# Four-layer conditional residual kernel in hand-synchronised Bass: mixed linear layer, argmax-expert gated MLP, top-2 MoE and LoRA layer, with split fp32r matmuls and layers 0 and 1 interleaved by row

A Trainium2 kernel in raw Bass, reviewed for correctness before it was run.

## The reference

~~~python
import numpy as np
import jax
import jax.numpy as jnp
def _softmax(x, axis=-1):
    return jax.nn.softmax(x, axis=axis)
def _gelu(x):
    return jax.nn.gelu(x, approximate=True)
def _silu(x):
    return jax.nn.silu(x)
def _sigmoid(x):
    return jax.nn.sigmoid(x)
def _layernorm(x, axis=-1, eps=1e-05):
    m = jnp.mean(x, axis=axis, keepdims=True)
    v = jnp.var(x, axis=axis, keepdims=True)
    return (x - m) / jnp.sqrt(v + eps)
def _scatter_add(tgt, idx, src, axis=0):
    return tgt.at[idx].add(src)
def _segment_sum(src, seg, n):
    return jax.ops.segment_sum(src, seg, n)
kernel_name = 'mk_cond_resid_d4_seqx_r4_8db887'
def setup_inputs(seed: int=0):
    np.random.seed(seed)
    _w = jnp.asarray
    def _rec_inputs():
        import jax
        import jax.numpy as jnp
        _rk = jax.random.key(seed)
        x = 7.22e-05 + 1 * jax.random.normal(jax.random.fold_in(_rk, 1), (4, 512, 256), jnp.float32)
        _lenS = 512 - jax.random.randint(jax.random.fold_in(_rk, 7), (4,), 0, max(1, 512 // 4) + 1, jnp.int32)
        _lenS2 = 512 - jax.random.randint(jax.random.fold_in(_rk, 8), (4,), 0, max(1, 512 // 4) + 1, jnp.int32)
        cond_8 = jax.random.uniform(jax.random.fold_in(_rk, 11), (4, 8), jnp.float32, 0.0, 0.999837)
        return (x, cond_8)
    x, cond_8 = _rec_inputs()
    def _L0_cond_setup():
        import jax, jax.numpy as jnp
        import numpy as np
        key = jax.random.key(seed)
        k1, k2, k3, k4, k5 = jax.random.split(key, 5)
        B, N, T, O, G = (32, 64, 256, 256, 8)
        x = jax.random.normal(k1, (B, N, T), dtype=jnp.float32)
        y = jax.random.uniform(k2, (B, G), dtype=jnp.float32)
        weight = jax.random.normal(k3, (G, O, T), dtype=jnp.float32) * (1.0 / np.sqrt(T))
        mask = jax.random.uniform(k4, (O, T), dtype=jnp.float32)
        bias = jax.random.normal(k5, (O,), dtype=jnp.float32)
        return {'x': x, 'y': y, 'weight': weight, 'mask': mask, 'bias': bias}
    _L0_cond_all = _L0_cond_setup()
    _L0_cond_in = {k: v for k, v in _L0_cond_all.items() if k in ('weight', 'mask', 'bias')}
    del _L0_cond_all
    def _L1_cond_setup():
        import jax, jax.numpy as jnp
        import numpy as np
        B, S, D = (16, 512, 256)
        E, H = (8, 512)
        key = jax.random.key(seed)
        ks = jax.random.split(key, 8)
        scale = 0.02
        x = jax.random.normal(ks[0], (B, S, D), dtype=jnp.float32)
        opcode_onehot = jax.random.uniform(ks[1], (B, E), dtype=jnp.float32)
        W_up = jax.random.normal(ks[2], (E, H, D), dtype=jnp.float32) * scale
        b_up = jnp.zeros((E, H), dtype=jnp.float32)
        W_gate = jax.random.normal(ks[3], (E, H, D), dtype=jnp.float32) * scale
        b_gate = jnp.zeros((E, H), dtype=jnp.float32)
        W_down = jax.random.normal(ks[4], (E, D, H), dtype=jnp.float32) * scale
        b_down = jnp.zeros((E, D), dtype=jnp.float32)
        return {'x': x, 'opcode_onehot': opcode_onehot, 'W_up': W_up, 'b_up': b_up, 'W_gate': W_gate, 'b_gate': b_gate, 'W_down': W_down, 'b_down': b_down}
    _L1_cond_all = _L1_cond_setup()
    _L1_cond_in = {k: v for k, v in _L1_cond_all.items() if k in ('W_up', 'b_up', 'W_gate', 'b_gate', 'W_down', 'b_down')}
    del _L1_cond_all
    def _L2_cond_setup():
        import jax, jax.numpy as jnp
        import numpy as np
        TOP_K = 2
        NUM_MOE_LAYERS = 12
        def _gemma_mlp(x, gate_w, up_w, down_w):
            g = jnp.einsum('bsh,hi->bsi', x, gate_w)
            u = jnp.einsum('bsh,hi->bsi', x, up_w)
            return jnp.einsum('bsi,ih->bsh', jax.nn.gelu(g, approximate=True) * u, down_w)
        key = jax.random.key(seed)
        ks = jax.random.split(key, 8)
        B, S, H, I, E = (32, 64, 256, 1024, 8)
        std = 0.02
        return {'x': jax.random.normal(ks[0], (B, S, H), jnp.float32), 'router_logits': jax.random.normal(ks[1], (B, E), jnp.float32), 'skill_gate': jax.random.normal(ks[2], (E, H, I), jnp.float32) * std, 'skill_up': jax.random.normal(ks[3], (E, H, I), jnp.float32) * std, 'skill_down': jax.random.normal(ks[4], (E, I, H), jnp.float32) * std, 'shared_gate': jax.random.normal(ks[5], (H, I), jnp.float32) * std, 'shared_up': jax.random.normal(ks[6], (H, I), jnp.float32) * std, 'shared_down': jax.random.normal(ks[7], (I, H), jnp.float32) * std}
    _L2_cond_all = _L2_cond_setup()
    _L2_cond_in = {k: v for k, v in _L2_cond_all.items() if k in ('skill_gate', 'skill_up', 'skill_down', 'shared_gate', 'shared_up', 'shared_down')}
    del _L2_cond_all
    def _L3_cond_setup():
        import jax, jax.numpy as jnp
        import numpy as np
        R = 16
        ALPHA = 32.0
        SCALING = ALPHA / R
        key = jax.random.key(seed)
        ks = jax.random.split(key, 6)
        B, T, C, O, E = (16, 375, 256, 256, 8)
        x = jax.random.normal(ks[0], (B, T, C), dtype=jnp.float32)
        w = jax.random.uniform(ks[1], (B, E), dtype=jnp.float32)
        W_base = jax.random.normal(ks[2], (O, C), dtype=jnp.float32) * 0.02
        b_base = jax.random.normal(ks[3], (O,), dtype=jnp.float32) * 0.02
        As = jax.random.normal(ks[4], (E, R, C), dtype=jnp.float32) * 0.02
        Bs = jax.random.normal(ks[5], (E, O, R), dtype=jnp.float32) * 0.02
        return {'x': x, 'w': w, 'W_base': W_base, 'b_base': b_base, 'As': As, 'Bs': Bs}
    _L3_cond_all = _L3_cond_setup()
    _L3_cond_in = {k: v for k, v in _L3_cond_all.items() if k in ('W_base', 'b_base', 'As', 'Bs')}
    del _L3_cond_all
    return {'x': x, 'cond_8': cond_8, 'L0_cond_weight': _L0_cond_in['weight'], 'L0_cond_mask': _L0_cond_in['mask'], 'L0_cond_bias': _L0_cond_in['bias'], 'L1_cond_W_up': _L1_cond_in['W_up'], 'L1_cond_b_up': _L1_cond_in['b_up'], 'L1_cond_W_gate': _L1_cond_in['W_gate'], 'L1_cond_b_gate': _L1_cond_in['b_gate'], 'L1_cond_W_down': _L1_cond_in['W_down'], 'L1_cond_b_down': _L1_cond_in['b_down'], 'L2_cond_skill_gate': _L2_cond_in['skill_gate'], 'L2_cond_skill_up': _L2_cond_in['skill_up'], 'L2_cond_skill_down': _L2_cond_in['skill_down'], 'L2_cond_shared_gate': _L2_cond_in['shared_gate'], 'L2_cond_shared_up': _L2_cond_in['shared_up'], 'L2_cond_shared_down': _L2_cond_in['shared_down'], 'L3_cond_W_base': _L3_cond_in['W_base'], 'L3_cond_b_base': _L3_cond_in['b_base'], 'L3_cond_As': _L3_cond_in['As'], 'L3_cond_Bs': _L3_cond_in['Bs']}
def reference(x, cond_8, L0_cond_weight, L0_cond_mask, L0_cond_bias, L1_cond_W_up, L1_cond_b_up, L1_cond_W_gate, L1_cond_b_gate, L1_cond_W_down, L1_cond_b_down, L2_cond_skill_gate, L2_cond_skill_up, L2_cond_skill_down, L2_cond_shared_gate, L2_cond_shared_up, L2_cond_shared_down, L3_cond_W_base, L3_cond_b_base, L3_cond_As, L3_cond_Bs):
    import jax
    import jax.numpy as jnp
    def _L0_cond_ref(x, y, weight, mask, bias):
        import jax, jax.numpy as jnp
        import numpy as np
        masked_w = weight * mask[None, :, :]
        w_bot = jnp.einsum('bg,got->bot', y, masked_w)
        return jnp.einsum('bnt,bot->bno', x, w_bot) + bias
    def _L1_cond_ref(x, opcode_onehot, W_up, b_up, W_gate, b_gate, W_down, b_down):
        import jax, jax.numpy as jnp
        import numpy as np
        B, S, D = (16, 512, 256)
        E, H = (8, 512)
        expert = jnp.argmax(opcode_onehot, axis=-1)
        wu, bu = (W_up[expert], b_up[expert])
        wg, bg = (W_gate[expert], b_gate[expert])
        wd, bd = (W_down[expert], b_down[expert])
        up = jnp.einsum('bsd,bhd->bsh', x, wu) + bu[:, None, :]
        gate = jnp.einsum('bsd,bhd->bsh', x, wg) + bg[:, None, :]
        hidden = jax.nn.silu(up) * gate
        out = jnp.einsum('bsh,bdh->bsd', hidden, wd) + bd[:, None, :]
        return out
    def _L2_cond_ref(x, router_logits, skill_gate, skill_up, skill_down, shared_gate, shared_up, shared_down):
        import jax, jax.numpy as jnp
        import numpy as np
        TOP_K = 2
        NUM_MOE_LAYERS = 12
        def _gemma_mlp(x, gate_w, up_w, down_w):
            g = jnp.einsum('bsh,hi->bsi', x, gate_w)
            u = jnp.einsum('bsh,hi->bsi', x, up_w)
            return jnp.einsum('bsi,ih->bsh', jax.nn.gelu(g, approximate=True) * u, down_w)
        B = x.shape[0]
        E = skill_gate.shape[0]
        rw = jax.nn.softmax(router_logits.astype(jnp.float32), axis=-1)
        w, sel = jax.lax.top_k(rw, TOP_K)
        w = w / w.sum(axis=-1, keepdims=True)
        w = w.astype(x.dtype)
        scale = 1.0 / NUM_MOE_LAYERS
        w = scale * w + (1.0 - scale) * jax.lax.stop_gradient(w)
        dense_w = jnp.zeros((B, E), x.dtype).at[jnp.arange(B)[:, None], sel].add(w)
        def step(acc, params):
            g, u, d, we = params
            return (acc + we[:, None, None] * _gemma_mlp(x, g, u, d), None)
        out, _ = jax.lax.scan(step, jnp.zeros_like(x), (skill_gate, skill_up, skill_down, dense_w.T))
        out = out + _gemma_mlp(x, shared_gate, shared_up, shared_down)
        return out
    def _L3_cond_ref(x, w, W_base, b_base, As, Bs):
        import jax, jax.numpy as jnp
        import numpy as np
        R = 16
        ALPHA = 32.0
        SCALING = ALPHA / R
        out = jnp.einsum('btc,oc->bto', x, W_base) + b_base
        h = jnp.einsum('btc,erc->bter', x, As)
        lora = jnp.einsum('bter,eor,be->bto', h, Bs, w)
        return out + lora * SCALING
    x = x + _L0_cond_ref(x, cond_8, L0_cond_weight, L0_cond_mask, L0_cond_bias)
    x = x + _L1_cond_ref(x, cond_8, L1_cond_W_up, L1_cond_b_up, L1_cond_W_gate, L1_cond_b_gate, L1_cond_W_down, L1_cond_b_down)
    x = x + _L2_cond_ref(x, cond_8, L2_cond_skill_gate, L2_cond_skill_up, L2_cond_skill_down, L2_cond_shared_gate, L2_cond_shared_up, L2_cond_shared_down)
    x = x + _L3_cond_ref(x, cond_8, L3_cond_W_base, L3_cond_b_base, L3_cond_As, L3_cond_Bs)
    return x
_drawn_inputs = setup_inputs
def setup_inputs(seed=0):
    import zlib
    import numpy as np
    out = dict(_drawn_inputs(seed))
    spreads = {'L1_cond_b_up': (0.0, 0.8), 'L1_cond_b_gate': (0.0, 0.8), 'L1_cond_b_down': (0.0, 0.1)}
    factors = {'L3_cond_b_base': 5.68}
    for name, (base, spread) in spreads.items():
        noise = np.random.default_rng([zlib.crc32(name.encode()), seed]).standard_normal(out[name].shape)
        drawn = base * np.exp(spread * noise) if base else spread * noise
        out[name] = jnp.asarray(drawn.astype(out[name].dtype))
    for name, factor in factors.items():
        out[name] = (out[name] * factor).astype(out[name].dtype)
    return out
~~~

## The kernel

A first version; none has passed the check yet.

The kernel runs all four residual layers on one core with `x` kept in SBUF. Apart from the lora matmuls, each matmul operand is split into a rounded float32r part and its remainder, so that three fast products stand in for one fp32 product. Layer 0 of row b+1 is computed while layer 1 of row b runs, and the weight tiles of layers 1 and 2 stream through one eight-slot ring chosen by the routed expert. Every hand-over between engines uses a semaphore that only grows, and most of the twelve layer-2 units run in per-engine `Fori` loops.

~~~python
from contextlib import ExitStack
import numpy as np
import concourse.bass as bass
from concourse import mybir
F32 = mybir.dt.float32
F32R = mybir.dt.float32r
I32 = mybir.dt.int32
ALU = mybir.AluOpType
ACT = mybir.ActivationFunctionType
AX = mybir.AxisListType
P = 128
B, T, D = 4, 512, 256
E = 8
CB = D // P
H1, H2 = 512, 1024
TILES1, TILES2 = H1 // P, H2 // P
UNITS2 = 3
WT = 3 * D
DOWN0 = 2 * D
N1 = B * TILES1
NUNITS = B * UNITS2
RAW = 8
SPLIT = 4
AHEAD = 2
RANK = 16
LORA_SCALE = 32.0 / RANK
MOE_SCALE = 1.0 / 12
GPAIR = 2
ROUTE_OFF = -3.0e38
C_COND, C_REP, C_B0, C_B3, C_REV, NCOLS = 0, 32, 36, 38, 40, 48
BU, BG, BD, NB1 = 0, TILES1, 2 * TILES1, 2 * TILES1 + CB
def build(nc, x_d, cols_d, w0_d, mask_d, w1_d, b1_d, w2_d, base_d, lora_a_d, lora_b_d, out_d):
    ctx = ExitStack()
    with ctx:
        def sb(name, shape, dt=F32):
            return ctx.enter_context(nc.sbuf_tensor(name, shape, dt))
        def psum(name, shape):
            return ctx.enter_context(nc.psum_tensor(name, shape, F32))
        def sem(name):
            return ctx.enter_context(nc.semaphore(name))
        x = sb("x", [P, B, CB, T])
        x_hi = sb("x_hi", [P, B * CB * T], F32R)
        x_lo = sb("x_lo", [P, B * CB * T], F32R)
        act = sb("act", [P, 2, T])
        hid = sb("hid", [P, 2, T])
        hid_hi = sb("hid_hi", [P, 2, T], F32R)
        hid_lo = sb("hid_lo", [P, 2, T], F32R)
        raw = sb("raw", [P, RAW, WT])
        w_hi = sb("w_hi", [P, SPLIT, WT], F32R)
        w_lo = sb("w_lo", [P, SPLIT, WT], F32R)
        w0 = sb("w0", [P, E, CB * D])
        mask = sb("mask", [P, CB * D])
        w0_sum = sb("w0_sum", [P, B, CB * D])
        w0_term = sb("w0_term", [P, CB * D])
        w0_masked = sb("w0_masked", [P, CB * D])
        w0_hi = sb("w0_hi", [P, CB * D], F32R)
        w0_lo = sb("w0_lo", [P, CB * D], F32R)
        base = sb("base", [P, CB * D])
        lora_a = sb("lora_a", [P, D])
        lora_b = sb("lora_b", [P, D])
        lora_bw = sb("lora_bw", [P, 2, D])
        w3 = sb("w3", [P, 2, CB * D])
        w3_hi = sb("w3_hi", [P, B, CB * D], F32R)
        w3_lo = sb("w3_lo", [P, B, CB * D], F32R)
        cols = sb("cols", [P, NCOLS])
        b1 = sb("b1", [P, B, NB1])
        r_eq = sb("r_eq", [P, B, E])
        r_rank = sb("r_rank", [P, B, E])
        r_one = sb("r_one", [P, 2, B, E])
        r_cond2 = sb("r_cond2", [P, B, E])
        r_exp = sb("r_exp", [P, B, E])
        r_prob = sb("r_prob", [P, B, E])
        r_max = sb("r_max", [P, 2, B])
        r_pick = sb("r_pick", [P, 2, B])
        r_sum = sb("r_sum", [P, B])
        r_inv = sb("r_inv", [P, B])
        r_two = sb("r_two", [P, 2, B])
        r_tot = sb("r_tot", [P, B])
        r_w = sb("r_w", [P, B, UNITS2])
        r_w12 = sb("r_w12", [P, B, UNITS2])
        unit_w = sb("unit_w", [P, B, UNITS2])
        expert_f = sb("expert_f", [P, B, UNITS2])
        expert = sb("expert", [P, NUNITS], I32)
        act_ps = psum("act_ps", [P, 2, T])
        lin_ps = psum("lin_ps", [P, 2, T])
        acc_ps = psum("acc_ps", [P, CB, T])
        aux_ps = psum("aux_ps", [P, CB, T])
        cols_in = sem("cols_in")
        x_in = [sem(f"x_in{b}") for b in range(B)]
        w0_in = [sem(f"w0_in{g}") for g in range(E // GPAIR)]
        mask_in = sem("mask_in")
        b1_in = [sem(f"b1_in{b}") for b in range(B)]
        l3_in = sem("l3_in")
        raw_in = [sem(f"raw_in{s}") for s in range(RAW)]
        out_stored = sem("out_stored")
        route = sem("route")
        route_exp = sem("route_exp")
        expert_ready = sem("expert_ready")
        unit_w_ready = sem("unit_w_ready")
        w0_step = sem("w0_step")
        w0_pool = sem("w0_pool")
        w0_summed = sem("w0_summed")
        w0_masked_ready = sem("w0_masked_ready")
        w0_hi_ready = sem("w0_hi_ready")
        w0_lo_ready = sem("w0_lo_ready")
        l0_done = sem("l0_done")
        l0_added = sem("l0_added")
        x0_hi_ready = sem("x0_hi_ready")
        x0_lo_ready = sem("x0_lo_ready")
        x_hi_ready = sem("x_hi_ready")
        x_lo_ready = sem("x_lo_ready")
        w_hi_ready = sem("w_hi_ready")
        w_lo_ready = sem("w_lo_ready")
        act_done = sem("act_done")
        lin_done = sem("lin_done")
        act_ready = sem("act_ready")
        hid_ready = sem("hid_ready")
        hid_hi_ready = sem("hid_hi_ready")
        hid_lo_ready = sem("hid_lo_ready")
        down_done = sem("down_done")
        unit_added = sem("unit_added")
        lora_bw_ready = sem("lora_bw_ready")
        lora_done = sem("lora_done")
        w3_ready = sem("w3_ready")
        w3_hi_ready = sem("w3_hi_ready")
        w3_lo_ready = sem("w3_lo_ready")
        l3_done = sem("l3_done")
        l3_added = sem("l3_added")
        def x_part(t, b, c):
            if isinstance(b, int):
                return t[:, (b * CB + c) * T:(b * CB + c + 1) * T]
            return t[:, bass.ds(b * (CB * T) + c * T, T)]
        def x_row(t, b):
            if isinstance(b, int):
                return t[:, b * CB * T:(b + 1) * CB * T]
            return t[:, bass.ds(b * (CB * T), CB * T)]
        x_flat = x[:, :, :, :].rearrange("p b c t -> p (b c t)")
        def cond(b, e):
            return cols[:, C_COND + b * E + e:C_COND + b * E + e + 1]
        def tile2(k, i):
            return k * TILES2 + (N1 + i)
        L3_BANKS = [aux_ps, None, None, acc_ps]
        def l3_bank(b, m):
            if b in (1, 2):
                return (act_ps if m == 0 else lin_ps)[:, b - 1, :]
            return L3_BANKS[b][:, m, :]
        block = ctx.enter_context(nc.Block())
        @block.sync
        def _(sp):
            def load_tile(n, j, src):
                if not isinstance(n, int) or n >= RAW:
                    sp.wait_ge(w_hi_ready, n - (RAW - 1))
                    sp.wait_ge(w_lo_ready, n - (RAW - 1))
                sp.dma_start(raw[:, j, :], src).then_inc(raw_in[j], 16)
            sp.dma_start(cols[:, :], cols_d).then_inc(cols_in, 16)
            sp.dma_start(x_row(x_flat, 0), x_d[0]).then_inc(x_in[0], 16)
            for g in range(0, E, GPAIR):
                sp.dma_start(w0[:, g:g + GPAIR, :], w0_d[:, g:g + GPAIR, :]).then_inc(w0_in[g // GPAIR], 16)
            sp.dma_start(mask[:, :], mask_d).then_inc(mask_in, 16)
            sp.wait_ge(expert_ready, 1)
            for b in range(B):
                e = sp.value_load(expert[0:1, b * UNITS2:b * UNITS2 + 1], min_val=0, max_val=E - 1)
                sp.dma_start(b1[:, b, :], b1_d[bass.ds(e, 1), :, :].rearrange("a p n -> (a p) n")).then_inc(b1_in[b], 16)
                for i in range(TILES1):
                    n = b * TILES1 + i
                    load_tile(n, n % RAW, w1_d[bass.ds(e, 1), i, :, :].rearrange("a p n -> (a p) n"))
                    if n in (1, 3, 5):
                        r = (n + 1) // 2
                        sp.dma_start(x_row(x_flat, r), x_d[r]).then_inc(x_in[r], 16)
            with sp.Fori(0, NUNITS) as k:
                e = sp.value_load(expert[0:1, bass.ds(k, 1)], min_val=0, max_val=E)
                for i in range(TILES2):
                    load_tile(tile2(k, i), i, w2_d[bass.ds(e, 1), i, :, :].rearrange("a p n -> (a p) n"))
            sp.dma_start(base[:, :], base_d).then_inc(l3_in, 16)
            sp.dma_start(lora_a[:, :], lora_a_d).then_inc(l3_in, 16)
            sp.dma_start(lora_b[:, :], lora_b_d).then_inc(l3_in, 16)
            for b in range(B):
                for m in range(CB):
                    sp.wait_ge(l3_added, b * CB + m + 1)
                    sp.dma_start(out_d[b, :, m, :], x[:, b, m, :]).then_inc(out_stored, 16)
            sp.wait_ge(out_stored, 16 * B * CB)
        @block.tensor
        def _(pe):
            def product(out, hi, lo, cols_of, mov_hi, mov_lo, first, last, done=None):
                n = len(cols_of)
                for q, c in enumerate(cols_of):
                    pe.matmul(out, hi[:, c:c + P], mov_hi[q], start=first and q == 0, stop=False)
                    pe.matmul(out, hi[:, c:c + P], mov_lo[q], start=False, stop=False)
                    mm = pe.matmul(out, lo[:, c:c + P], mov_hi[q], start=False, stop=last and q == n - 1)
                if done is not None:
                    mm.then_inc(done, 1)
            def up(n, j, xh, xl):
                hi, lo = w_hi[:, j % SPLIT, :], w_lo[:, j % SPLIT, :]
                pe.wait_ge(w_hi_ready, n + 1)
                pe.wait_ge(w_lo_ready, n + 1)
                if not isinstance(n, int) or n >= 2:
                    pe.wait_ge(act_ready, n - 1)
                product(act_ps[:, j % 2, :], hi, lo, [c * P for c in range(CB)], xh, xl, True, True, act_done)
                if not isinstance(n, int) or n >= 2:
                    pe.wait_ge(hid_ready, n - 1)
                product(lin_ps[:, j % 2, :], hi, lo, [D + c * P for c in range(CB)], xh, xl, True, True, lin_done)
            def down(n, j, first, last, unit):
                pe.wait_ge(hid_lo_ready, n + 1)
                if first and not (isinstance(unit, int) and unit == 0):
                    pe.wait_ge(unit_added, unit)
                hi, lo = w_hi[:, j % SPLIT, :], w_lo[:, j % SPLIT, :]
                for m in range(CB):
                    product(acc_ps[:, m, :], hi, lo, [DOWN0 + m * P], [hid_hi[:, j % 2, :]], [hid_lo[:, j % 2, :]],
                            first, last, down_done if m == CB - 1 else None)
            def x_parts(b):
                return [x_part(x_hi, b, c) for c in range(CB)], [x_part(x_lo, b, c) for c in range(CB)]
            def layer0(b):
                pe.wait_ge(x0_hi_ready, b + 1)
                pe.wait_ge(x0_lo_ready, b + 1)
                pe.wait_ge(w0_hi_ready, b + 1)
                pe.wait_ge(w0_lo_ready, b + 1)
                if b >= 1:
                    pe.wait_ge(l0_added, b)
                xh, xl = x_parts(b)
                for m in range(CB):
                    product(aux_ps[:, m, :], w0_hi[:, :], w0_lo[:, :], [c * D + m * P for c in range(CB)],
                            xh, xl, True, True, l0_done if m == CB - 1 else None)
            def lora(b):
                if b == 0:
                    pe.wait_ge(l3_in, 48)
                    pe.wait_ge(l0_added, B)
                else:
                    pe.wait_ge(w3_ready, b)
                pe.wait_ge(lora_bw_ready, b + 1)
                for c in range(CB):
                    mm = pe.matmul(aux_ps[:, 0, c * D:(c + 1) * D], lora_a[:, c * P:(c + 1) * P],
                                   lora_bw[:, b % 2, :], start=True, stop=True)
                mm.then_inc(lora_done, 1)
            def layer3(b):
                pe.wait_ge(x_hi_ready, 2 * B + b + 1)
                pe.wait_ge(x_lo_ready, 2 * B + b + 1)
                pe.wait_ge(w3_hi_ready, b + 1)
                pe.wait_ge(w3_lo_ready, b + 1)
                if b == B - 1:
                    pe.wait_ge(unit_added, B + NUNITS)
                xh, xl = x_parts(b)
                for m in range(CB):
                    product(l3_bank(b, m), w3_hi[:, b, :], w3_lo[:, b, :], [c * D + m * P for c in range(CB)],
                            xh, xl, True, True, l3_done)
            layer0(0)
            for n in range(N1):
                b, i = divmod(n, TILES1)
                if i == 0:
                    pe.wait_ge(x_hi_ready, b + 1)
                    pe.wait_ge(x_lo_ready, b + 1)
                up(n, n % RAW, *x_parts(b))
                if n >= 1:
                    down(n - 1, (n - 1) % RAW, (n - 1) % TILES1 == 0, i == 0, (n - 1) // TILES1)
                if i == 1 and b + 1 < B:
                    layer0(b + 1)
            def unit2(k, row, last=False):
                pe.wait_ge(x_hi_ready, row + (B + 1))
                pe.wait_ge(x_lo_ready, row + (B + 1))
                xh, xl = x_parts(row)
                for i in range(TILES2):
                    up(tile2(k, i), i, xh, xl)
                    down(tile2(k, i - 1), (i - 1) % RAW, i == 1, i == 0, k + B)
                    if last and 1 <= i <= B:
                        lora(i - 1)
            with pe.Fori(0, NUNITS - 1) as k:
                unit2(k, pe.snap(k // UNITS2))
            unit2(NUNITS - 1, B - 1, last=True)
            layer3(0)
            down(tile2(NUNITS, -1), RAW - 1, False, True, None)
            for b in range(1, B):
                layer3(b)
        @block.scalar
        def _(act_e):
            def split_weights(n, j):
                act_e.wait_ge(raw_in[j], 16 * (n // RAW + 1) if isinstance(n, int) else n * 2 + (16 - 2 * j))
                if not isinstance(n, int) or n >= SPLIT:
                    act_e.wait_ge(down_done, n - (SPLIT - 1))
                act_e.activation(w_hi[:, j % SPLIT, :], raw[:, j, :], ACT.Copy).then_inc(w_hi_ready, 1)
            def activate(n, j, func, bias):
                act_e.wait_ge(act_done, n + 1)
                if not isinstance(n, int) or n >= 2:
                    act_e.wait_ge(hid_ready, n - 1)
                act_e.activation(act[:, j % 2, :], act_ps[:, j % 2, :], func, bias=bias).then_inc(act_ready, 1)
            def split_hidden(n, j):
                act_e.wait_ge(hid_ready, n + 1)
                if not isinstance(n, int) or n >= 2:
                    act_e.wait_ge(down_done, n - 1)
                act_e.activation(hid_hi[:, j % 2, :], hid[:, j % 2, :], ACT.Copy).then_inc(hid_hi_ready, 1)
            def split_x(b, ready):
                act_e.activation(x_row(x_hi, b), x_row(x_flat, b), ACT.Copy).then_inc(ready, 1)
            def split_w0(b):
                act_e.wait_ge(w0_masked_ready, b + 1)
                if b >= 1:
                    act_e.wait_ge(l0_done, b)
                act_e.activation(w0_hi[:, :], w0_masked[:, :], ACT.Copy).then_inc(w0_hi_ready, 1)
            act_e.wait_ge(route, 3)
            act_e.activation(r_exp[:, :, :], r_prob[:, :, :], ACT.Exp).then_inc(route_exp, 1)
            act_e.wait_ge(x_in[0], 16)
            split_x(0, x0_hi_ready)
            split_weights(0, 0)
            split_w0(0)
            split_weights(1, 1)
            act_e.wait_ge(l0_added, 1)
            split_x(0, x_hi_ready)
            for n in range(N1):
                b, i = divmod(n, TILES1)
                if i == 0:
                    act_e.wait_ge(b1_in[b], 16)
                activate(n, n % RAW, ACT.Silu, b1[:, b, BU + i:BU + i + 1])
                split_weights(n + AHEAD, (n + AHEAD) % RAW)
                split_hidden(n, n % RAW)
                if i == 0 and b + 1 < B:
                    split_w0(b + 1)
                    act_e.wait_ge(x_in[b + 1], 16)
                    split_x(b + 1, x0_hi_ready)
                if i == 1 and b >= 1:
                    act_e.wait_ge(unit_added, b)
                    split_x(b - 1, x_hi_ready)
                if i == 2 and b + 1 < B:
                    act_e.wait_ge(l0_added, b + 2)
                    split_x(b + 1, x_hi_ready)
            def unit2(k, first=False, last=False):
                for i in range(TILES2):
                    n = tile2(k, i)
                    activate(n, i, ACT.Gelu_apprx_tanh, 0.0)
                    if not last or i + AHEAD < TILES2:
                        split_weights(tile2(k, i + AHEAD), (i + AHEAD) % RAW)
                    split_hidden(n, i)
                    if first and i == 1:
                        act_e.wait_ge(unit_added, B)
                        split_x(B - 1, x_hi_ready)
                    if last and 2 <= i < 2 + B:
                        act_e.wait_ge(w3_ready, i - 1)
                        act_e.activation(w3_hi[:, i - 2, :], w3[:, i % 2, :], ACT.Copy).then_inc(w3_hi_ready, 1)
                    if last and 3 <= i < 2 + B:
                        split_x(i - 3, x_hi_ready)
            unit2(0, first=True)
            with act_e.Fori(1, NUNITS - 1) as k:
                unit2(k)
            unit2(NUNITS - 1, last=True)
            act_e.wait_ge(unit_added, B + NUNITS)
            split_x(B - 1, x_hi_ready)
        @block.vector
        def _(dve):
            step = [0]
            def routed(ins):
                step[0] += 1
                ins.then_inc(route, 1)
                dve.wait_ge(route, step[0])
            c8 = cols[:, C_COND:C_COND + B * E].rearrange("p (b e) -> p b e", b=B)
            rev = cols[:, C_REV:C_REV + E].rearrange("p (a e) -> p a e", a=1).to_broadcast([P, B, E])
            def each(t):
                return t.rearrange("p (b a) -> p b a", a=1).to_broadcast([P, B, E])
            def pick(q, values):
                if q:
                    routed(dve.tensor_reduce(r_max[:, q, :], values, AX.X, ALU.max))
                routed(dve.tensor_tensor(r_eq[:, :, :], values, each(r_max[:, q, :]), ALU.is_ge))
                routed(dve.tensor_tensor(r_rank[:, :, :], r_eq[:, :, :], rev, ALU.mult))
                routed(dve.tensor_reduce(r_pick[:, q, :], r_rank[:, :, :], AX.X, ALU.max))
                routed(dve.tensor_tensor(r_one[:, q, :, :], rev, each(r_pick[:, q, :]), ALU.is_equal))
            def routing():
                dve.wait_ge(cols_in, 16)
                routed(dve.memset(expert_f[:, :, :], float(E)))
                routed(dve.tensor_reduce(r_max[:, 0, :], c8, AX.X, ALU.max))
                routed(dve.tensor_tensor(r_prob[:, :, :], c8, each(r_max[:, 0, :]), ALU.subtract))
                pick(0, c8)
                routed(dve.scalar_tensor_tensor(out=r_cond2[:, :, :].rearrange("p b e -> p (b e)"),
                                                in0=r_one[:, 0, :, :].rearrange("p b e -> p (b e)"), scalar=ROUTE_OFF,
                                                in1=cols[:, C_COND:C_COND + B * E], op0=ALU.mult, op1=ALU.add))
                pick(1, r_cond2[:, :, :])
                for q in range(2):
                    routed(dve.tensor_scalar(expert_f[:, :, q], r_pick[:, q, :], -1.0, float(E), ALU.mult, ALU.add))
                dve.tensor_copy(expert[:, :], expert_f[:, :, :].rearrange("p b u -> p (b u)")).then_inc(expert_ready, 1)
            def routing_weights():
                dve.wait_ge(route_exp, 1)
                routed(dve.tensor_reduce(r_sum[:, :], r_exp[:, :, :], AX.X, ALU.add))
                routed(dve.reciprocal(r_inv[:, :], r_sum[:, :]))
                routed(dve.tensor_tensor(r_prob[:, :, :], r_exp[:, :, :], each(r_inv[:, :]), ALU.mult))
                routed(dve.memset(unit_w[:, :, :], 1.0))
                for q in range(2):
                    routed(dve.tensor_tensor(r_rank[:, :, :], r_prob[:, :, :], r_one[:, q, :, :], ALU.mult))
                    routed(dve.tensor_reduce(r_two[:, q, :], r_rank[:, :, :], AX.X, ALU.add))
                routed(dve.tensor_tensor(r_tot[:, :], r_two[:, 0, :], r_two[:, 1, :], ALU.add))
                routed(dve.reciprocal(r_inv[:, :], r_tot[:, :]))
                for q in range(2):
                    routed(dve.tensor_tensor(r_w[:, :, q], r_two[:, q, :], r_inv[:, :], ALU.mult))
                    routed(dve.tensor_scalar(r_w12[:, :, q], r_w[:, :, q], MOE_SCALE, None, ALU.mult))
                    last = dve.scalar_tensor_tensor(out=unit_w[:, :, q], in0=r_w[:, :, q], scalar=1.0 - MOE_SCALE,
                                                    in1=r_w12[:, :, q], op0=ALU.mult, op1=ALU.add)
                last.then_inc(unit_w_ready, 1)
                dve.wait_ge(unit_w_ready, 1)
            sums = [0]
            def sum_w0(rows, gs):
                for g in gs:
                    dve.wait_ge(w0_in[g // GPAIR], 16)
                    if g >= 1:
                        dve.wait_ge(w0_step, sums[0])
                    for b in rows:
                        if g == 0:
                            ins = dve.tensor_scalar(w0_sum[:, b, :], w0[:, g, :], cond(b, g), None, ALU.mult)
                        else:
                            ins = dve.scalar_tensor_tensor(out=w0_sum[:, b, :], in0=w0[:, g, :], scalar=cond(b, g),
                                                           in1=w0_sum[:, b, :], op0=ALU.mult, op1=ALU.add)
                        sums[0] += 1
                        ins.then_inc(w0_step, 1)
            def split_w0(b):
                dve.wait_ge(w0_hi_ready, b + 1)
                dve.tensor_tensor(w0_lo[:, :], w0_masked[:, :], w0_hi[:, :].bitcast(F32),
                                  ALU.subtract).then_inc(w0_lo_ready, 1)
            def split_weights(n, j, part, parts=2):
                a, z = part * WT // parts, (part + 1) * WT // parts
                if part == 0:
                    dve.wait_ge(w_hi_ready, n + 1)
                ins = dve.tensor_tensor(w_lo[:, j % SPLIT, a:z], raw[:, j, a:z],
                                        w_hi[:, j % SPLIT, a:z].bitcast(F32), ALU.subtract)
                if part == parts - 1:
                    ins.then_inc(w_lo_ready, 1)
            def hidden(n, j, bias):
                dve.wait_ge(act_ready, n + 1)
                dve.wait_ge(lin_done, n + 1)
                if bias is None:
                    ins = dve.tensor_tensor(hid[:, j % 2, :], lin_ps[:, j % 2, :], act[:, j % 2, :], ALU.mult)
                else:
                    ins = dve.scalar_tensor_tensor(out=hid[:, j % 2, :], in0=lin_ps[:, j % 2, :], scalar=bias,
                                                   in1=act[:, j % 2, :], op0=ALU.add, op1=ALU.mult)
                ins.then_inc(hid_ready, 1)
            def split_hidden(n, j):
                dve.wait_ge(hid_hi_ready, n + 1)
                dve.tensor_tensor(hid_lo[:, j % 2, :], hid[:, j % 2, :], hid_hi[:, j % 2, :].bitcast(F32),
                                  ALU.subtract).then_inc(hid_lo_ready, 1)
            def split_x(b, hi_ready, count, ready):
                dve.wait_ge(hi_ready, count)
                dve.tensor_tensor(x_row(x_lo, b), x_row(x_flat, b), x_row(x_hi, b).bitcast(F32),
                                  ALU.subtract).then_inc(ready, 1)
            def add_l0(b):
                dve.wait_ge(l0_done, b + 1)
                for m in range(CB):
                    ins = dve.scalar_tensor_tensor(out=x[:, b, m, :], in0=aux_ps[:, m, :],
                                                   scalar=cols[:, C_B0 + m:C_B0 + m + 1], in1=x[:, b, m, :],
                                                   op0=ALU.add, op1=ALU.add)
                ins.then_inc(l0_added, 1)
            def add_l1(b):
                dve.wait_ge(down_done, (b + 1) * TILES1)
                for m in range(CB):
                    ins = dve.scalar_tensor_tensor(out=x[:, b, m, :], in0=acc_ps[:, m, :],
                                                   scalar=b1[:, b, BD + m:BD + m + 1], in1=x[:, b, m, :],
                                                   op0=ALU.add, op1=ALU.add)
                ins.then_inc(unit_added, 1)
            def add_l2(k, row):
                dve.wait_ge(down_done, tile2(k, TILES2))
                uw = unit_w[:, :, :].rearrange("p b u -> p (b u)")
                w = uw[:, k:k + 1] if isinstance(k, int) else uw[:, bass.ds(k, 1)]
                ins = dve.scalar_tensor_tensor(out=x_row(x_flat, row), in0=acc_ps[:, :, :].rearrange("p c t -> p (c t)"),
                                               scalar=w, in1=x_row(x_flat, row), op0=ALU.mult, op1=ALU.add)
                ins.then_inc(unit_added, 1)
            def add_l3(b):
                for m in range(CB):
                    dve.wait_ge(l3_done, b * CB + m + 1)
                    dve.scalar_tensor_tensor(out=x[:, b, m, :], in0=l3_bank(b, m),
                                             scalar=cols[:, C_B3 + m:C_B3 + m + 1], in1=x[:, b, m, :],
                                             op0=ALU.add, op1=ALU.add).then_inc(l3_added, 1)
            routing()
            routing_weights()
            sum_w0([0, 1], range(E))
            dve.wait_ge(mask_in, 16)
            dve.wait_ge(w0_step, sums[0])
            dve.tensor_tensor(w0_masked[:, :], w0_sum[:, 0, :], mask[:, :], ALU.mult).then_inc(w0_masked_ready, 1)
            sum_w0([2], range(1))
            split_w0(0)
            split_weights(0, 0, 0, 1)
            sum_w0([2], range(1, 4))
            add_l0(0)
            split_weights(1, 1, 0, 1)
            split_x(0, x_hi_ready, 1, x_lo_ready)
            dve.wait_ge(w0_step, sums[0])
            dve.engine_nop().then_inc(w0_summed, 1)
            for n in range(N1):
                b, i = divmod(n, TILES1)
                if i == 0:
                    dve.wait_ge(b1_in[b], 16)
                hidden(n, n % RAW, b1[:, b, BG + i:BG + i + 1])
                split_weights(n + AHEAD, (n + AHEAD) % RAW, 0)
                split_hidden(n, n % RAW)
                split_weights(n + AHEAD, (n + AHEAD) % RAW, 1)
                if i == 0 and b + 1 < B:
                    split_w0(b + 1)
                if b == 0 and i in (1, 2):
                    sum_w0([2], range(2 * i + 2, 2 * i + 4))
                if b == 0 and i == 3:
                    dve.wait_ge(w0_step, sums[0])
                    dve.engine_nop().then_inc(w0_summed, 1)
                if i == 0 and b >= 1:
                    add_l1(b - 1)
                if i == 1 and b >= 1:
                    split_x(b - 1, x_hi_ready, 2 * b + 1, x_lo_ready)
                if i == 2 and b + 1 < B:
                    add_l0(b + 1)
                if i == 3 and b + 1 < B:
                    split_x(b + 1, x_hi_ready, 2 * b + 2, x_lo_ready)
            def unit2(k, row, first=False, last=False):
                for i in range(TILES2):
                    n = tile2(k, i)
                    ahead = not last or i + AHEAD < TILES2
                    hidden(n, i, None)
                    if ahead:
                        split_weights(tile2(k, i + AHEAD), (i + AHEAD) % RAW, 0)
                    split_hidden(n, i)
                    if ahead:
                        split_weights(tile2(k, i + AHEAD), (i + AHEAD) % RAW, 1)
                    if i == 0:
                        if first:
                            add_l1(B - 1)
                        else:
                            add_l2(k - 1, row)
                    if first and i == 1:
                        split_x(B - 1, x_hi_ready, 2 * B, x_lo_ready)
                    if last and i < B:
                        if i == 0:
                            dve.wait_ge(l3_in, 48)
                        if i >= 2:
                            dve.wait_ge(lora_done, i - 1)
                        dve.tensor_scalar(lora_bw[:, i % 2, :], lora_b[:, :], cols[:, C_REP + i:C_REP + i + 1],
                                          LORA_SCALE, ALU.mult, ALU.mult).then_inc(lora_bw_ready, 1)
                    if last and 2 <= i < 2 + B:
                        b = i - 2
                        dve.wait_ge(lora_done, b + 1)
                        if b >= 2:
                            dve.wait_ge(w3_hi_ready, b - 1)
                        dve.tensor_tensor(w3[:, i % 2, :], aux_ps[:, 0, :], base[:, :], ALU.add).then_inc(w3_ready, 1)
                    if last and 3 <= i < 3 + B:
                        b = i - 3
                        dve.wait_ge(w3_hi_ready, b + 1)
                        dve.tensor_tensor(w3_lo[:, b, :], w3[:, b % 2, :], w3_hi[:, b, :].bitcast(F32),
                                          ALU.subtract).then_inc(w3_lo_ready, 1)
                    if last and 4 <= i < 3 + B:
                        split_x(i - 4, x_hi_ready, 2 * B + i - 3, x_lo_ready)
            unit2(0, None, first=True)
            with dve.Fori(1, NUNITS - 1) as k:
                unit2(k, dve.snap((k - 1) // UNITS2))
            unit2(NUNITS - 1, B - 1, last=True)
            dve.wait_ge(w3_hi_ready, B)
            add_l2(NUNITS - 1, B - 1)
            add_l3(0)
            split_x(B - 1, x_hi_ready, 3 * B, x_lo_ready)
            for b in range(1, B):
                add_l3(b)
        @block.gpsimd
        def _(pool):
            def split_x(b):
                pool.wait_ge(x0_hi_ready, b + 1)
                pool.tensor_tensor(x_row(x_lo, b), x_row(x_flat, b), x_row(x_hi, b).bitcast(F32),
                                   ALU.subtract).then_inc(x0_lo_ready, 1)
            def mask_w0(b):
                pool.wait_ge(w0_lo_ready, b)
                pool.tensor_tensor(w0_masked[:, :], w0_sum[:, b, :], mask[:, :],
                                   ALU.mult).then_inc(w0_masked_ready, 1)
            split_x(0)
            pool.wait_ge(mask_in, 16)
            pool.wait_ge(w0_summed, 1)
            mask_w0(1)
            split_x(1)
            b, done = B - 1, 0
            for g in range(E):
                pool.wait_ge(w0_in[g // GPAIR], 16)
                if g == 0:
                    pool.wait_ge(cols_in, 16)
                dst = w0_sum[:, b, :] if g == 0 else w0_term[:, :]
                pool.tensor_scalar(dst, w0[:, g, :], cond(b, g), None, ALU.mult).then_inc(w0_pool, 1)
                done += 1
                pool.wait_ge(w0_pool, done)
                if g >= 1:
                    pool.tensor_tensor(w0_sum[:, b, :], w0_sum[:, b, :], w0_term[:, :], ALU.add).then_inc(w0_pool, 1)
                    done += 1
                    pool.wait_ge(w0_pool, done)
                if g == 4:
                    pool.wait_ge(w0_summed, 2)
                    mask_w0(2)
                    split_x(2)
            mask_w0(3)
            split_x(3)
def kernel(x, cond_8, L0_cond_weight, L0_cond_mask, L0_cond_bias, L1_cond_W_up, L1_cond_b_up, L1_cond_W_gate,
           L1_cond_b_gate, L1_cond_W_down, L1_cond_b_down, L2_cond_skill_gate, L2_cond_skill_up, L2_cond_skill_down,
           L2_cond_shared_gate, L2_cond_shared_up, L2_cond_shared_down, L3_cond_W_base, L3_cond_b_base, L3_cond_As,
           L3_cond_Bs):
    import concourse.bacc as bacc
    from concourse.bass_utils import run_bass_kernel_spmd
    def arr(a):
        return np.asarray(a)
    def in_blocks(a):
        a = np.swapaxes(arr(a), -1, -2)
        a = a.reshape(*a.shape[:-2], CB, P, a.shape[-1])
        return np.swapaxes(a, -3, -2)
    def tiles(a, lin, down):
        n, _, h = a.shape
        both = [w.reshape(n, CB, P, h // P, P).transpose(0, 3, 2, 1, 4).reshape(n, h // P, P, D) for w in (a, lin)]
        return np.concatenate([*both, down.reshape(n, h // P, P, D)], axis=-1)
    def swap(a):
        return np.swapaxes(arr(a), -1, -2)
    def with_shared(skill, shared):
        return np.concatenate([arr(skill), arr(shared)[None]], axis=0)
    cond = arr(cond_8)
    cols = np.zeros((P, NCOLS), np.float32)
    cols[:, C_COND:C_COND + B * E] = cond.reshape(1, B * E)
    cols[:, C_REP:C_REP + B] = np.repeat(cond.T, RANK, axis=0)
    cols[:, C_B0:C_B0 + CB] = arr(L0_cond_bias).reshape(CB, P).T
    cols[:, C_B3:C_B3 + CB] = arr(L3_cond_b_base).reshape(CB, P).T
    cols[:, C_REV:C_REV + E] = np.arange(E, 0, -1, dtype=np.float32)
    b1 = np.concatenate([arr(L1_cond_b_up).reshape(E, TILES1, P), arr(L1_cond_b_gate).reshape(E, TILES1, P),
                         arr(L1_cond_b_down).reshape(E, CB, P)], axis=1).transpose(0, 2, 1)
    arrays = {
        "x_in": arr(x).reshape(B, T, CB, P).transpose(0, 3, 2, 1),
        "cols_in": cols,
        "w0_in": in_blocks(L0_cond_weight).transpose(1, 0, 2, 3).reshape(P, E, CB * D),
        "mask_in": in_blocks(L0_cond_mask).reshape(P, CB * D),
        "w1_in": tiles(swap(L1_cond_W_up), swap(L1_cond_W_gate), swap(L1_cond_W_down)),
        "b1_in": b1,
        "w2_in": tiles(with_shared(L2_cond_skill_gate, L2_cond_shared_gate),
                       with_shared(L2_cond_skill_up, L2_cond_shared_up),
                       with_shared(L2_cond_skill_down, L2_cond_shared_down)),
        "base_in": in_blocks(L3_cond_W_base).reshape(P, CB * D),
        "lora_a_in": arr(L3_cond_As).reshape(E * RANK, D),
        "lora_b_in": swap(L3_cond_Bs).reshape(E * RANK, D),
    }
    arrays = {name: np.ascontiguousarray(a) for name, a in arrays.items()}
    nc = bacc.Bacc("TRN2", target_bir_lowering=False, num_devices=1)
    args = [nc.dram_tensor(name, a.shape, F32, kind="ExternalInput").ap() for name, a in arrays.items()]
    out = nc.dram_tensor("out", (B, P, CB, T), F32, kind="ExternalOutput").ap()
    build(nc, *args, out)
    r = run_bass_kernel_spmd(nc, [arrays], core_ids=[0])
    return r.results[0]["out"].transpose(0, 3, 2, 1).reshape(B, T, D)
~~~

## The check

The check is the build for the chip, then a run in the instruction-level simulator with its race detector on. The run must end, and the outputs must be finite and agree with the reference within bounds. The ways it can end:

A. it passes
B. a data race: two accesses to the same memory (SBUF, PSUM or DRAM) that nothing orders, a PSUM bank conflict among them
C. a semaphore race: a wait that different increments can meet, or an increment or clear that is not ordered with a wait and can change what the wait sees
D. deadlock or hang: instructions wait on each other for ever, whether the build finds the cycle, the simulator stops, or the run times out
E. NaN or inf turns up in an output or on the way
F. wrong values: finite, but they differ from the reference by more than the check allows
G. a read of memory that was never written or still holds another tile's data, or an access out of bounds
H. the build refuses the kernel: no space, an operand or instruction that the hardware rules do not allow, or a check of the builder such as low-precision accumulation
I. the chip stops the program with an error

## The review, before the run

**Space and layout.** SBUF comes to about 174 KiB per partition. PSUM is exactly eight banks in four tensors. `tiles`, `in_blocks` and the `b1` packing match the slices taken from them. `E - r_pick` gives the lowest index among ties, as argmax and top_k do.

**Weight ring.** `load_tile` waits for `n - (RAW - 1)` on both split semaphores, so tile n-8 has been consumed. The register form `n * 2 + (16 - 2 * j)` equals 16*(n//8+1). `w_hi` reuse waits for `down_done` at n-3, which is tile n-4. Safe.

**PSUM.** `act_ps` and `lin_ps` are rewritten only after `act_ready` and `hid_ready` reach n-1. `acc_ps` is guarded by `unit_added`, and `aux_ps` by `l0_added`, then `w3_ready`. The Trainium skill's PSUM page says that two engines on one bank and quadrant collide; these waits keep them apart. The two lora groups share a bank with `start=True`, but neither accumulates afterwards.

**Layer 0 weights.** The chain `w0_masked_ready`, `w0_hi_ready`, `w0_lo_ready`, `l0_done` orders every reuse. `w0_masked_ready` has two producers, but the Pool engine first waits on `w0_lo_ready`. `w0_summed` covers rows 1 and 2.

**Shared DMA semaphores.** `l3_in` and `out_stored` are only waited on at their full totals.

**Deadlock.** A trace of the prologue and n = 0 to 8 finds a producer for every wait.

**x split counts, the least trusted place.** `x_hi_ready` counts two interleaved kinds of split. ACT issues them as follows:

- prologue: row 0 after layer 0, count 1
- b=0, i=2: row 1 after layer 0, count 2
- b=1, i=1: row 0 after layer 1, count 3
- b=1, i=2: row 2 after layer 0, count 4
- b=2, i=1: row 1 after layer 1, count 5
- b=2, i=2: row 3 after layer 0, count 6
- then 7 and 8 for rows 2 and 3 after layer 1

DVE agrees: its `split_x` calls wait for `2 * b + 1` and `2 * b + 2`, and `x_lo_ready` follows the same sequence. Layer 1 of rows 0 to 3 therefore needs counts 1, 2, 4 and 6.

PE waits with `pe.wait_ge(x_hi_ready, b + 1)` and the same for `x_lo_ready`, which gives 1, 2, 3 and 4. For row 2, count 3 only says that row 0 has been split after layer 1. Row 3 is short by two.

No other wait closes this gap. `up(8)` also needs `w_hi_ready` and `w_lo_ready` at 9, and `act_ready` and `hid_ready` at 7. All four are posted in trip n=6 before DVE reaches `add_l0(2)`. ACT's `split_x(2, x_hi_ready)` waits for `l0_added` 3, which that add posts. DVE writes `x_lo` row 2 later still, at the end of n=7.

PE has finished `down(6)` by then and can start `up(8)` as soon as `w_lo_ready` reaches 9. It reads `x_hi` and `x_lo` row 2 while ACT and DVE have yet to rewrite them. Neither writer waits for `up(8)`, so the accesses are unordered in both directions. The old contents are finite, the pre-layer-0 split, so values would also be wrong, but the race detector should speak first.

**Later counts.** `row + (B + 1)` gives 5, 6, 7, 8 against needs of 3, 5, 7, 8, which is safe. Layer 3 waits for 9 to 12, which is correct. `unit_added` at `k + B` matches `add_l2(k - 1)`.

**Numerics.** The three-product split drops only the lo-by-lo term. Routing and layer formulas match the reference.

**Build.** The residual risks are `k // UNITS2` on a register, the register-addressed scalar in `add_l2`, and activation support.

A 1%, B 88%, C 2%, D 1%, E 0%, F 3%, G 1%, H 4%, I 0%

Forecast: B

## The result

The version failed with a data race.

~~~text
RaceCondition: Single-core race (core 0)
WRITE(x_hi) without proper synchronization with prior op READ(x_hi) which is PE instruction #183, but this WRITE is only synchronized with PE instructions through #150.
Prior Instruction I-573 :  PE Matmult out=[dt.float32@lin_ps_set:[[1024, 128], [1, 512]]] in=[dt.float32r@x_hi_set+2048:[[4096, 128], [1, 512]], dt.float32r@w_lo_set+256:[[3072, 128], [1, 128]]] start_tensor_calc=False stop_tensor_calc=False tile_size=(128, 128) tile_position=(0, 0) 
Current Instruction I-1368 : ACT Activation wait:S[l0_added]>=3 out=[dt.float32r@x_hi_set+2048:[[4096, 128], [1, 1024]]] in=[dt.float32@x_set+2048:[[4096, 128], [1, 1024]], 0, 1, 0] func=ActivationFunctionType.Copy  update:S[x_hi_ready]++1
~~~

## The repair

A later version passed the same check. Against the failing version:

~~~diff
--- before.py
+++ after.py
@@ -105,10 +105,8 @@
         w0_lo_ready = sem("w0_lo_ready")
         l0_done = sem("l0_done")
         l0_added = sem("l0_added")
-        x0_hi_ready = sem("x0_hi_ready")
-        x0_lo_ready = sem("x0_lo_ready")
-        x_hi_ready = sem("x_hi_ready")
-        x_lo_ready = sem("x_lo_ready")
+        x_hi_ready = [sem(f"x_hi_ready{layer}") for layer in range(4)]
+        x_lo_ready = [sem(f"x_lo_ready{layer}") for layer in range(4)]
         w_hi_ready = sem("w_hi_ready")
         w_lo_ready = sem("w_lo_ready")
         act_done = sem("act_done")
@@ -210,8 +208,8 @@
             def x_parts(b):
                 return [x_part(x_hi, b, c) for c in range(CB)], [x_part(x_lo, b, c) for c in range(CB)]
             def layer0(b):
-                pe.wait_ge(x0_hi_ready, b + 1)
-                pe.wait_ge(x0_lo_ready, b + 1)
+                pe.wait_ge(x_hi_ready[0], b + 1)
+                pe.wait_ge(x_lo_ready[0], b + 1)
                 pe.wait_ge(w0_hi_ready, b + 1)
                 pe.wait_ge(w0_lo_ready, b + 1)
                 if b >= 1:
@@ -232,8 +230,8 @@
                                    lora_bw[:, b % 2, :], start=True, stop=True)
                 mm.then_inc(lora_done, 1)
             def layer3(b):
-                pe.wait_ge(x_hi_ready, 2 * B + b + 1)
-                pe.wait_ge(x_lo_ready, 2 * B + b + 1)
+                pe.wait_ge(x_hi_ready[3], b + 1)
+                pe.wait_ge(x_lo_ready[3], b + 1)
                 pe.wait_ge(w3_hi_ready, b + 1)
                 pe.wait_ge(w3_lo_ready, b + 1)
                 if b == B - 1:
@@ -246,16 +244,16 @@
             for n in range(N1):
                 b, i = divmod(n, TILES1)
                 if i == 0:
-                    pe.wait_ge(x_hi_ready, b + 1)
-                    pe.wait_ge(x_lo_ready, b + 1)
+                    pe.wait_ge(x_hi_ready[1], b + 1)
+                    pe.wait_ge(x_lo_ready[1], b + 1)
                 up(n, n % RAW, *x_parts(b))
                 if n >= 1:
                     down(n - 1, (n - 1) % RAW, (n - 1) % TILES1 == 0, i == 0, (n - 1) // TILES1)
                 if i == 1 and b + 1 < B:
                     layer0(b + 1)
             def unit2(k, row, last=False):
-                pe.wait_ge(x_hi_ready, row + (B + 1))
-                pe.wait_ge(x_lo_ready, row + (B + 1))
+                pe.wait_ge(x_hi_ready[2], row + 1)
+                pe.wait_ge(x_lo_ready[2], row + 1)
                 xh, xl = x_parts(row)
                 for i in range(TILES2):
                     up(tile2(k, i), i, xh, xl)
@@ -286,8 +284,8 @@
                 if not isinstance(n, int) or n >= 2:
                     act_e.wait_ge(down_done, n - 1)
                 act_e.activation(hid_hi[:, j % 2, :], hid[:, j % 2, :], ACT.Copy).then_inc(hid_hi_ready, 1)
-            def split_x(b, ready):
-                act_e.activation(x_row(x_hi, b), x_row(x_flat, b), ACT.Copy).then_inc(ready, 1)
+            def split_x(b, layer):
+                act_e.activation(x_row(x_hi, b), x_row(x_flat, b), ACT.Copy).then_inc(x_hi_ready[layer], 1)
             def split_w0(b):
                 act_e.wait_ge(w0_masked_ready, b + 1)
                 if b >= 1:
@@ -296,12 +294,12 @@
             act_e.wait_ge(route, 3)
             act_e.activation(r_exp[:, :, :], r_prob[:, :, :], ACT.Exp).then_inc(route_exp, 1)
             act_e.wait_ge(x_in[0], 16)
-            split_x(0, x0_hi_ready)
+            split_x(0, 0)
             split_weights(0, 0)
             split_w0(0)
             split_weights(1, 1)
             act_e.wait_ge(l0_added, 1)
-            split_x(0, x_hi_ready)
+            split_x(0, 1)
             for n in range(N1):
                 b, i = divmod(n, TILES1)
                 if i == 0:
@@ -312,13 +310,13 @@
                 if i == 0 and b + 1 < B:
                     split_w0(b + 1)
                     act_e.wait_ge(x_in[b + 1], 16)
-                    split_x(b + 1, x0_hi_ready)
+                    split_x(b + 1, 0)
                 if i == 1 and b >= 1:
                     act_e.wait_ge(unit_added, b)
-                    split_x(b - 1, x_hi_ready)
+                    split_x(b - 1, 2)
                 if i == 2 and b + 1 < B:
                     act_e.wait_ge(l0_added, b + 2)
-                    split_x(b + 1, x_hi_ready)
+                    split_x(b + 1, 1)
             def unit2(k, first=False, last=False):
                 for i in range(TILES2):
                     n = tile2(k, i)
@@ -328,18 +326,18 @@
                     split_hidden(n, i)
                     if first and i == 1:
                         act_e.wait_ge(unit_added, B)
-                        split_x(B - 1, x_hi_ready)
+                        split_x(B - 1, 2)
                     if last and 2 <= i < 2 + B:
                         act_e.wait_ge(w3_ready, i - 1)
                         act_e.activation(w3_hi[:, i - 2, :], w3[:, i % 2, :], ACT.Copy).then_inc(w3_hi_ready, 1)
                     if last and 3 <= i < 2 + B:
-                        split_x(i - 3, x_hi_ready)
+                        split_x(i - 3, 3)
             unit2(0, first=True)
             with act_e.Fori(1, NUNITS - 1) as k:
                 unit2(k)
             unit2(NUNITS - 1, last=True)
             act_e.wait_ge(unit_added, B + NUNITS)
-            split_x(B - 1, x_hi_ready)
+            split_x(B - 1, 3)
         @block.vector
         def _(dve):
             step = [0]
@@ -428,10 +426,10 @@
                 dve.wait_ge(hid_hi_ready, n + 1)
                 dve.tensor_tensor(hid_lo[:, j % 2, :], hid[:, j % 2, :], hid_hi[:, j % 2, :].bitcast(F32),
                                   ALU.subtract).then_inc(hid_lo_ready, 1)
-            def split_x(b, hi_ready, count, ready):
-                dve.wait_ge(hi_ready, count)
+            def split_x(b, layer):
+                dve.wait_ge(x_hi_ready[layer], b + 1)
                 dve.tensor_tensor(x_row(x_lo, b), x_row(x_flat, b), x_row(x_hi, b).bitcast(F32),
-                                  ALU.subtract).then_inc(ready, 1)
+                                  ALU.subtract).then_inc(x_lo_ready[layer], 1)
             def add_l0(b):
                 dve.wait_ge(l0_done, b + 1)
                 for m in range(CB):
@@ -471,7 +469,7 @@
             sum_w0([2], range(1, 4))
             add_l0(0)
             split_weights(1, 1, 0, 1)
-            split_x(0, x_hi_ready, 1, x_lo_ready)
+            split_x(0, 1)
             dve.wait_ge(w0_step, sums[0])
             dve.engine_nop().then_inc(w0_summed, 1)
             for n in range(N1):
@@ -492,11 +490,11 @@
                 if i == 0 and b >= 1:
                     add_l1(b - 1)
                 if i == 1 and b >= 1:
-                    split_x(b - 1, x_hi_ready, 2 * b + 1, x_lo_ready)
+                    split_x(b - 1, 2)
                 if i == 2 and b + 1 < B:
                     add_l0(b + 1)
                 if i == 3 and b + 1 < B:
-                    split_x(b + 1, x_hi_ready, 2 * b + 2, x_lo_ready)
+                    split_x(b + 1, 1)
             def unit2(k, row, first=False, last=False):
                 for i in range(TILES2):
                     n = tile2(k, i)
@@ -513,7 +511,7 @@
                         else:
                             add_l2(k - 1, row)
                     if first and i == 1:
-                        split_x(B - 1, x_hi_ready, 2 * B, x_lo_ready)
+                        split_x(B - 1, 2)
                     if last and i < B:
                         if i == 0:
                             dve.wait_ge(l3_in, 48)
@@ -533,7 +531,7 @@
                         dve.tensor_tensor(w3_lo[:, b, :], w3[:, b % 2, :], w3_hi[:, b, :].bitcast(F32),
                                           ALU.subtract).then_inc(w3_lo_ready, 1)
                     if last and 4 <= i < 3 + B:
-                        split_x(i - 4, x_hi_ready, 2 * B + i - 3, x_lo_ready)
+                        split_x(i - 4, 3)
             unit2(0, None, first=True)
             with dve.Fori(1, NUNITS - 1) as k:
                 unit2(k, dve.snap((k - 1) // UNITS2))
@@ -541,15 +539,15 @@
             dve.wait_ge(w3_hi_ready, B)
             add_l2(NUNITS - 1, B - 1)
             add_l3(0)
-            split_x(B - 1, x_hi_ready, 3 * B, x_lo_ready)
+            split_x(B - 1, 3)
             for b in range(1, B):
                 add_l3(b)
         @block.gpsimd
         def _(pool):
             def split_x(b):
-                pool.wait_ge(x0_hi_ready, b + 1)
+                pool.wait_ge(x_hi_ready[0], b + 1)
                 pool.tensor_tensor(x_row(x_lo, b), x_row(x_flat, b), x_row(x_hi, b).bitcast(F32),
-                                   ALU.subtract).then_inc(x0_lo_ready, 1)
+                                   ALU.subtract).then_inc(x_lo_ready[0], 1)
             def mask_w0(b):
                 pool.wait_ge(w0_lo_ready, b)
                 pool.tensor_tensor(w0_masked[:, :], w0_sum[:, b, :], mask[:, :],
~~~

## Why

**The cause.** Before the repair, `x_hi_ready` and `x_lo_ready` each counted three kinds of split in one number: row ready for layer 1, row ready for layer 2, row ready for layer 3. ACT's first six posts to `x_hi_ready`, from the prologue on, come in this order:

| Count | Row | Split for | Posted at |
|---|---|---|---|
| 1 | 0 | layer 1 | prologue |
| 2 | 1 | layer 1 | b=0, i=2 |
| 3 | 0 | layer 2 | b=1, i=1 |
| 4 | 2 | layer 1 | b=1, i=2 |
| 5 | 1 | layer 2 | b=2, i=1 |
| 6 | 3 | layer 1 | b=2, i=2 |

DVE posts `x_lo_ready` in the same sequence, and its own waits (`2 * b + 1`, `2 * b + 2`) follow it. PE instead waits with `pe.wait_ge(x_hi_ready, b + 1)` and the same line for `x_lo_ready`. That gives 1, 2, 3, 4, while layer 1 of rows 0 to 3 needs 1, 2, 4, 6. At row 2 the wait is met by row 0's split for layer 2.

**Matching the message.** Offset 2048 in `x_hi` is row 2, since a row is 1024 elements. The write's `wait:S[l0_added]>=3` is `b + 2` with b=1, which is ACT's `split_x(b + 1, x_hi_ready)` in trip n=6.

Count PE matmuls: `layer0` issues 12, `up` 12 and `down` 6.

| After | Matmuls so far |
|---|---|
| `layer0(0)`, `up(0)` | 24 |
| n=1, with `layer0(1)` | 54 |
| n=2, n=3, n=4 | 72, 90, 108 |
| n=5, with `layer0(2)` | 138 |
| `up(6)` | 150 |
| `down(5)`, `up(7)`, `down(6)` | 156, 168, 174 |
| activation product of `up(8)` | 180 |

Number 183 is then the third matmul of the `lin_ps` product of `up(8)`, `lo` times `mov_hi[0]`. The printed operands agree: `lin_ps` half 0, `w_lo` slot 0 at column 256, and `x_hi` row 2.

Number 150 is the last matmul of `up(6)`. The ACT write reaches it through DVE: `hidden` for n=6 waits for `lin_done` 7, and `add_l0(2)` comes after it. Nothing orders the write after a later matmul, and nothing orders `up(8)` after the write. The tool lists the read as the prior operation, so the detector met PE's read of row 2 before ACT's write.

**The repair.** The lists `x_hi_ready = [... for layer in range(4)]` and `x_lo_ready` give each layer its own counter. The lines that remove the fault are:

- the layer-1 waits on `x_hi_ready[1]` and `x_lo_ready[1]` at `b + 1`;
- the layer-1 splits in ACT and DVE that post to index 1.

Only the split of row b can bring that counter to b + 1, so the wait now means what it says. No instruction moves, and a missing order is supplied, so this is a cure and not a silencing of the check.

Renaming `x0_hi_ready` and `x0_lo_ready` to index 0 changes no order. The layer-3 waits of 9 to 12 were already exact. The layer-2 waits of 5 to 8 met needs of 3, 5, 7, 8, so they were safe. Those edits follow from the new scheme. A smaller change would be `max(1, 2 * b)` in the two layer-1 waits (not run).

**Not settled.** The tool reported one pair. By the code, `x_lo` of row 2 and both parts of row 3 (need 6, wait 4) have the same gap, but no run above shows them. The size of the resulting error is not shown either.

## On a chip

It would be a real hazard on a chip: the semaphores in the code are all that orders the engines, so PE may multiply the layer-1 weights of row 2 or 3 by the row's split made before layer 0, or by a half-replaced one, and give finite wrong values with no error. This rests on the code and on the Trainium skill's "Trainium Architecture — The Big Picture", which calls unsynchronised concurrent access to the same memory a real hazard. How often chip timing would expose it is not shown.

## The review in hindsight

The forecast was right, and it named the pair of accesses that the tool reported. The deciding step was listing the posts to `x_hi_ready` in program order with the row each belongs to, then setting the needs 1, 2, 4, 6 against PE's `b + 1`. The second step checked whether another wait of `up(8)` closed the gap; all of them are posted before DVE reaches `add_l0(2)`.

One sentence claims more than was shown: "PE has finished `down(6)` by then". On DVE, `hid_lo_ready` 7 is posted before `w_lo_ready` 9, which lets `down(6)` start, but nothing says its six matmuls have ended. The argument did not need it. A race needs only that no wait orders the two accesses, which the review states separately.

## What to carry to other kernels

When one semaphore counts several kinds of event, write out the increments in program order with what each one announces, and compare every wait's number with that list. Interleaving two phases in one loop changes the list, so a wait of the form `b + 1` that fits the first rows can be met by another phase's post later. One counter per kind of event, posted by one engine in row order, lets the wait for row b be `b + 1`, and this repair passed with no instruction moved.
